# A change to a kernel

A Trainium2 kernel in raw Bass. Each change is traced through the code before it is run; then its result is given, and at the end why.

## The inputs

From the reference program:

~~~python
kernel_name = 'mk_metaformer_d2_conv_nchw128_r4_d44d09'
~~~

The reference program's inputs, by name, type and shape:

~~~text
x: float32 [8, 32, 24, 24]
L0_conv_W_trans: float32 [96, 32]
L0_ffn_gate_w: float32 [16, 32]
L0_ffn_gate_b: float32 [16]
L0_ffn_weight1: float32 [16, 33, 128]
L0_ffn_weight2: float32 [16, 129, 32]
L1_conv_Wconv: float32 [32, 32]
L1_conv_bconv: float32 [32]
L1_conv_Wa: float32 [81, 81]
L1_conv_ba: float32 [81]
L1_conv_Wb: float32 [81, 81]
L1_conv_bb: float32 [81]
L1_conv_Wc: float32 [81, 81]
L1_conv_bc: float32 [81]
L1_ffn_ffn_w1: float32 [33, 19, 32, 128]
L1_ffn_ffn_b1: float32 [33, 19, 128]
L1_ffn_ffn_w2: float32 [33, 19, 128, 32]
L1_ffn_ffn_b2: float32 [33, 19, 32]
L1_ffn_wq: float32 [33, 19, 32, 32]
L1_ffn_wk: float32 [33, 19, 32, 32]
L1_ffn_wv: float32 [33, 19, 32, 32]
L1_ffn_wo: float32 [33, 19, 32, 32]
L1_ffn_attn_mask: bool [33, 19]
L1_ffn_ffn_mask: bool [33, 19]
~~~

## The kernel

This version passes the check below. Parts that the changes do not touch are left out, as marked.

~~~python
from contextlib import ExitStack
import concourse.bass as bass
import numpy as np
from concourse import mybir
B, C, HH, WW = 8, 32, 24, 24
S = HH * WW
P = 128
TB = P // C
T = B // TB
HS = S // 2
HEADS, HD, NBR = 4, C // 4, 9
PW = WW + 2
QS = S // 4
TRI = 3
E_, H1, K_ = 16, 128, 8
SC_, NCH = 96, S // 96
FULL, TAIL = S // P, S % P
R, NP = 9, 3
R2, NPT = R * R, NP * NP
RV = HH // NP
V2 = RV * RV
BAND = NP * V2
GRP = P // NPT
NGRP = -(-B * C // GRP)
GW = GRP * NPT
ALL = NGRP - 1
END = B * C - ALL * GRP
GW_END = END * NPT
NB_, NOPS = 33, 19
# ... lines 30 to 71 left out
def metaformer(nc, x, L0_conv_W_trans, L0_ffn_gate_w, L0_ffn_gate_b, L0_ffn_weight1, L0_ffn_weight2,
# ... lines 73 to 78 left out
    with ctx:
        def sb(name, shape, dt=f32):
            return ctx.enter_context(nc.sbuf_tensor(name, shape, dt))
        def sem(name):
            return ctx.enter_context(nc.semaphore(name))
        cst = sb("cst", [P, NCST])
        def con(name, rows=P, first=0):
            return cst[first:first + rows, OFF[name][0]:OFF[name][1]]
        idn = con("idn")
        prods = sb("prods", [P, T, NBR + 1, S])
        x_in = prods[:, :, NBR, :]
        xs = [None] + [sb(f"x{i}", [P, T, S]) for i in (1, 2, 3)]
        sq = sb("sq", [P, T, S])
        xc = sb("xc", [P, T, S])
        std = sb("std", [P, QS])
        rstd = sb("rstd", [P, QS])
# ... lines 95 to 105 left out
        attn = sb("attn", [P, NBR, QS])
        smax2 = sb("smax2", [P, 2, QS])
        smax = sb("smax", [P, QS])
        srec = sb("srec", [P, QS])
# ... lines 110 to 116 stand in the diff
        ntop = sb("ntop", [P, 1])
        psum_ = sb("psum_", [P, 1])
        prec = sb("prec", [P, 1])
        yT = sb("yT", [P, FULL + 1, T, P])
        pickT = sb("pickT", [P, FULL + 1, P])
        pool_bd = sb("pool_bd", [P, TB, TB * B])
        ew1 = sb("ew1", [P, TB, H1])
        eb1 = sb("eb1", [E_, H1])
        ew2 = sb("ew2", [P, E_, 2, C])
        eb2 = sb("eb2", [E_, 2, C])
        ew2_sum = sb("ew2_sum", [P, E_])
        eb2_sum = sb("eb2_sum", [E_, 1])
        hid_x = sb("hid_x", [H1, E_, 32])
        eout_bd = sb("eout_bd", [P, 2, B, C])
# ... lines 131 to 142 left out
        x3b = sb("x3b", [P, T, S])
        fw1 = sb("fw1", [P, H1])
        fw2 = sb("fw2", [H1, C])
        fb1 = sb("fb1", [H1, 1])
        fb2 = sb("fb2", [P, 1])
        fb2_row = sb("fb2_row", [1, C])
        one = sb("one", [1, 1])
        tok_h = sb("tok_h", [H1, 1])
        token = sb("token", [1, C])
        relu_h = prods[:, 0, 0:B, :]
# ... lines 153 to 158 left out
        both = sb("both", [1, NB_ * NOPS])
# ... lines 160 to 185 left out
        PS = ctx.enter_context(nc.psum_tensor("PS", [P, 8, 512], f32))
        x_ld = [sem(f"x_ld{i}") for i in range(3)]
        c0_in, c1_in, c2_in, gb_ld, w_ld, wconv_ld, ew_ld, mask_ld, out_st = (
            sem(n) for n in ("c0_in", "c1_in", "c2_in", "gb_ld", "w_ld", "wconv_ld", "ew_ld", "mask_ld", "out_st"))
        border0, sq_set, eps_set, bd_zero, xT_ones, code_st = (
            sem(n) for n in ("border0", "sq_set", "eps_set", "bd_zero", "xT_ones", "code_st"))
        wT_done, wT_copied, mab_done, mab_copied = (
            sem(n) for n in ("wT_done", "wT_copied", "mab_done", "mab_copied"))
        xc_rdy, xc_copied, sq_rdy, var_rdy, std_rdy, rstd_rdy, rwide_rdy, y_rdy = (
            sem(n) for n in ("xc_rdy", "xc_copied", "sq_rdy", "var_rdy", "std_rdy", "rstd_rdy", "rwide_rdy", "y_rdy"))
        qkv_done, qkv_rdy, prod_rdy, gprod_rdy, score_rdy, smax_rdy, sdiff_rdy, sexp_rdy, ssum_rdy = (
            sem(n) for n in ("qkv_done", "qkv_rdy", "prod_rdy", "gprod_rdy", "score_rdy", "smax_rdy", "sdiff_rdy", "sexp_rdy",
                             "ssum_rdy"))
        srec_rdy, norm_dve, norm_pool, spread_rdy, tap_rdy, padd_rdy, vadd_rdy = (
# ... lines 200 to 208 stand in the diff
        eo_done, eobd_rdy, scat_done, ewc_sum, ewc_rdy, scat_copied = (
            sem(n) for n in ("eo_done", "eobd_rdy", "scat_done", "ewc_sum", "ewc_rdy", "scat_copied"))
        pT_done, xT_rdy, u_done, u_rdy, gram_done, gram_rdy, cval_rdy, yv_done, yv_rdy, back_done = (
            sem(n) for n in ("pT_done", "xT_rdy", "u_done", "u_rdy", "gram_done", "gram_rdy", "cval_rdy", "yv_done",
                             "yv_rdy", "back_done"))
        late_rdy, next_rdy, h_upd, row_done, ctl_step, ctrl_rdy, fw_ld, aw_ld = (
# ... lines 215 to 234 stand in the diff
            return a.rearrange("p (r i c j) -> p i j r c", r=RV, i=NP, c=RV)[:, i, :, :, :]
        def band(first, i):
            return PS[:, first + i // 2, (i % 2) * BAND:(i % 2 + 1) * BAND].rearrange("p (j r c) -> p j r c", j=NP, r=RV)
# ... lines 238 to 245 left out
        QKV = [(0, 0, 0), (1, 0, 2), (0, 1, 4), (1, 1, 6), (2, 0, 0), (2, 1, 4)]
# ... lines 247 to 252 left out
        GROUPS = T * NBR // TRI
        def ring(p):
            return RING[p % len(RING)]
        def taps(a, t, q, dy):
# ... lines 257 to 272 stand in the diff
        FW_DMAS = 16 * 2
        ADVE_R = 1 + B * ADVE_B
        def pool_src(j, e):
            a = PS[j * C:(j + 1) * C, 3, 0:T * E_ * TB].rearrange("c (t g e b) -> c e b g t", t=T, b=TB, e=TB)
# ... lines 277 to 283 left out
        def hid_cells():
            a = hid_x[:, 0, 0:B]
            return bass.AP(a.tensor, a.offset, [a.ap[0], [TB * 32, TB], [32 + B, TB], [1, B]])
        def flat2(a):
            return a.rearrange("p (g s) -> p g s", g=2)
        x_sem = (None, x1_rdy, x2_rdy, x3_rdy)
        y_sem = (y_rdy, y_rdy, y_rdy, h_upd)
        def pair(i):
            return min(2, NPT - 2 * i)
# ... lines 293 to 300 left out
        def wait_for(eng, signal, value):
            eng.wait_ge(signal, value)
            if not isinstance(value, int):
                eng.sem_inc(waited, 1)
# ... lines 305 to 314 left out
        def _(sp):
# ... lines 316 to 326 left out
            for i, (w, b) in enumerate(((L1_conv_Wa, L1_conv_ba), (L1_conv_Wb, L1_conv_bb), (L1_conv_Wc, L1_conv_bc))):
                dst = (wa, wb, wc)[i]
# ... lines 329 to 372 left out
        def _(pool):
# ... lines 374 to 456 left out
            nc.gpsimd.tensor_tensor(bits, bits, rowc[:, :], ALU.add).then_inc(code_st, 1)
            pool.wait_ge(code_st, 5)
            nc.gpsimd.tensor_scalar(bits, bits, -float(NONE), None, ALU.add).then_inc(code_st, 1)
            pool.wait_ge(code_st, 6)
            nc.gpsimd.tensor_tensor(bits, bits, anyf[:, :], ALU.mult).then_inc(code_st, 1)
            pool.wait_ge(code_st, 7)
            nc.gpsimd.tensor_scalar(bits, bits, float(NONE), None, ALU.add).then_inc(code_st, 1)
            x2_sum()
            for t in range(T):
                pool.wait_ge(h_upd, t + 1)
# ... lines 467 to 469 left out
        def _(pe):
            def keep_clock(n, bank):
                for i in range(n):
                    nc.tensor.matmul(PS[:, bank, 0:HS], sq[:, 0, 0:P], sq[:, 0, 0:HS], start=True, stop=True)
# ... lines 474 to 478 left out
            def variances(i):
                mean = con("mean").rearrange("p (t m) -> p t m", t=T)
                for t in range(T):
                    for q in range(4):
                        if q % 2 == 0:
                            pe.wait_ge(sq_rdy, 2 * (T * i + t) + q // 2 + 1)
                        last = nc.tensor.matmul(PS[32 * q:32 * q + 32, VB[i], 0:QS], mean[:, t, :], sq[:, t, q * QS:(q + 1) * QS],
                                                start=(t == 0), stop=(t == T - 1), skip_group_check=True)
                last.then_inc(var_rdy, 1)
                if i != 2:
# ... lines 489 to 499 stand in the diff
                variances(i)
                widen(i)
            pe.wait_ge(sq_set, 1)
            keep_clock(3, 7)
# ... lines 504 to 507 left out
            pe.wait_ge(xc_copied, 1)
            nc.tensor.transpose(PS[0:C, 0, WT:WT + 96], w_nat[:, :], idn[0:96, 0:96])
            nc.tensor.transpose(PS[0:C, 0, WG:WG + E_], gw_nat[:, :], idn[0:E_, 0:E_])
            nc.tensor.transpose(PS[0:C, 0, WG + E_:WG + E_ + C], wc_nat[:, :], idn[0:C, 0:C]).then_inc(wT_done, 1)
# ... lines 512 to 514 left out
            def qkv_product(i):
                w, t, bank = QKV[i]
# ... lines 517 to 519 left out
                if i == 1:
                    pe.wait_ge(xc_copied, T)
# ... lines 522 to 552 left out
            def sums(m):
                pe.wait_ge(sexp_rdy, m + 1)
                for n in range(m * TRI, (m + 1) * TRI):
                    last = nc.tensor.matmul(PS[:, SUM_BANK, 0:QS], idn, att[:, n, :], start=(n == 0), stop=(n == NBR - 1),
                                            skip_group_check=True)
                if m == NBR // TRI - 1:
                    last.then_inc(ssum_rdy, 1)
# ... lines 560 to 567 left out
            def spreads(g):
                t, m = divmod(g, NBR // TRI)
                pe.wait_ge(*((norm_dve, 1) if m == 0 else (norm_pool, m)))
                for h in range(2):
                    if g >= 2 or g + h == 2:
                        pe.wait_ge(tap_rdy, 4 * g - 2)
                    for q in (2 * h, 2 * h + 1):
                        last = nc.tensor.matmul(PS[:, ring(2 * g + h)[q % 2], 0:TRI * QS], band_of(t, q),
                                                attn[32 * q:32 * q + 32, m * TRI:(m + 1) * TRI, :], start=True, stop=True)
# ... lines 577 to 587 stand in the diff
            add_tap(2)
            spreads(2)
            pe.wait_ge(padd_rdy, 1)
# ... lines 591 to 606 left out
            pe.wait_ge(padd_rdy, 8)
            add_tap(15)
            pe.wait_ge(vadd_rdy, 1)
# ... lines 610 to 615 stand in the diff
                for g in range(2):
                    last = nc.tensor.matmul(PS[:, g, 0:HS], gate_bd[:, t, :], cut(y, t)[:, g, :],
                                            start=(t == 0), stop=(t == T - 1), skip_group_check=True)
            last.then_inc(logit_done, 1)
            for c in range(FULL + 1):
                w = P if c < FULL else TAIL
                for t in range(T):
                    last = nc.tensor.transpose(PS[0:w, 4 + c // 2, ((c % 2) * T + t) * P:((c % 2) * T + t + 1) * P],
# ... lines 624 to 634 stand in the diff
            pe.wait_ge(yT_rdy, 3)
            for t in range(T):
                for c in range(FULL + 1):
                    w = P if c < FULL else TAIL
                    pe.wait_ge(pickT_rdy, 1 + c // FULL)
                    last = nc.tensor.matmul(PS[:, 3, 64 * t:64 * t + 64], yT[0:w, c, t, :],
# ... lines 641 to 650 stand in the diff
                                            patches(pick, i), start=(kind == 0), stop=True, skip_group_check=True)
                    if kind == 1 and i > 0:
                        last.then_inc(xc_rdy, 1)
# ... lines 654 to 676 stand in the diff
            pe.wait_ge(eobd_rdy, 1)
            scatter(0, 1)
            scatter(1, 1)
            variances(2)
            pe.wait_ge(eobd_rdy, 2)
            pe.wait_ge(xc_copied, 2 * T + 1)
            scatter(0, 0)
            widen(2)
            pe.wait_ge(xc_copied, 2 * T + 2)
            scatter(1, 0)
            def pixels_out(i):
                if i < T:
                    pe.wait_ge(scat_copied, i + 1)
# ... lines 690 to 702 stand in the diff
            for i in range(1, PAIRS):
                pixels_out(i)
                mab_product(i - 1)
# ... lines 706 to 737 left out
            yv_quad(0)
            gram_quad(3)
            yv_quad(1)
# ... lines 741 to 746 stand in the diff
                for p in range(NPT):
                    last = nc.tensor.transpose(PS[:, BACK_BANK[t] + p // 6, (p % 6) * V2:(p % 6 + 1) * V2],
                                               yv3[:, p, t * P:(t + 1) * P], idn[0:V2, 0:V2])
                last.then_inc(back_done, 1)
            def first_token(h_, bank):
                nc.tensor.transpose(PS[0:1, bank, 0:C], h_[0:C, 0, 0:1], idn[0:C, 0:C]).then_inc(row_done, 1)
            pe.wait_ge(x3_rdy, 1)
            first_token(xs[3], 6)
            for t in range(T):
                centre(3, xs[3], t)
            variances(3)
            pe.wait_ge(ctl_step, 2)
            cr = pe.alloc_register("pe_code")
# ... lines 760 to 793 stand in the diff
            keep_clock(1, 1)
            pe.wait_ge(xc_copied, 4 * T)
            with pe.While(lambda: pe.snap(cr) < NONE):
                c_ = pe.snap(cr, min_val=0, max_val=4 * NB_ * NOPS - 1)
                with pe.If((c_ & 2) > 0):
                    na = pe.snap(runs_a, min_val=0, max_val=NB_)
                    wait_for(pe, aw_ld, na * 64 + 64)
# ... lines 801 to 829 left out
                    pe.reg_add(runs_a, runs_a, 1)
                with pe.If((c_ & 1) > 0):
                    na = pe.snap(runs_a, min_val=0, max_val=NB_)
# ... lines 833 to 847 stand in the diff
                with pe.If((c_ & 1) < 1):
                    na = pe.snap(runs_a, min_val=0, max_val=NB_)
                    nf = pe.snap(runs_f, min_val=0, max_val=NB_)
                    wait_for(pe, h_upd, na * T + nf * T + T)
# ... lines 852 to 857 left out
        def _(act):
            act.dma_start(cst[:, 0:OFF["mean"][0]], consts[:, 0:OFF["mean"][0]]).then_inc(c0_in, 16)
            act.dma_start(x_in[:, 1, :], x[TB:B].rearrange("b c h w -> (b c) (h w)")).then_inc(x_ld[2], 16)
            def layernorm(i, eps):
# ... lines 862 to 866 left out
                def keep(t):
# ... lines 868 to 873 left out
                    last.then_inc(xc_copied, 1)
# ... lines 875 to 887 left out
            def qkv_out(i):
                w, t, bank = QKV[i]
                act.wait_ge(qkv_done, i + 1)
                src = PS[:, bank:bank + 2, 0:HS]
                if w == 0:
                    nc.scalar.copy(cut(q_sb, t), src).then_inc(qkv_rdy, 1)
                else:
                    nc.scalar.copy(inner((kpad, vpad)[w - 1], t), rows24(src)).then_inc(qkv_rdy, 1)
# ... lines 896 to 900 left out
            nc.scalar.copy(wcT[0:V2 + 1, :].rearrange("k (r c) -> k r c", r=RV),
                           PS[0:V2 + 1, 7, P:P + R2].rearrange("k (r c) -> k r c", r=R)[:, 0:RV, 0:RV]).then_inc(mab_copied, 1)
            qkv_out(5)
            for m in range(NBR // TRI):
                act.wait_ge(sdiff_rdy, m + 1)
                nc.scalar.activation(att[:, m * TRI:(m + 1) * TRI, :], att[:, m * TRI:(m + 1) * TRI, :], ACT.Exp,
                                     scale=HD ** -0.5).then_inc(sexp_rdy, 1)
# ... lines 908 to 910 left out
            act.wait_ge(logit_done, 1)
            act.wait_ge(gb_ld, 16)
            nc.scalar.activation(logit[:, :].rearrange("p (g s) -> p g s", g=2), PS[:, 0:2, 0:HS], ACT.Identity,
                                 bias=gb[:, :]).then_inc(logit_rdy, 1)
# ... lines 915 to 920 stand in the diff
                nc.scalar.copy(yT[0:w, c:c + n, :, :].rearrange("k c t p -> k (c t p)"), PS[0:w, 4 + c // 2, 0:n * T * P]).then_inc(yT_rdy, 1)
            load_table(ACT.Gelu)
            act.wait_ge(pool_done, 1)
            act.wait_ge(border0, 1)
            for j in (2, 3):
                for e in range(TB):
# ... lines 927 to 933 stand in the diff
                act.wait_ge(scat_done, t + 1)
                for g in range(2):
                    src, px = piece(2, t, g)
                    last = nc.scalar.copy(xs[2][:, t, px], src)
                last.then_inc(scat_copied, 1)
            act.wait_ge(x1_half, 1)
# ... lines 940 to 946 stand in the diff
                g0, n = QUADS[k]
                act.wait_ge(gram_done, k + 1)
                full = n if g0 + n < NGRP else n - 1
                last = nc.scalar.copy(cval[:, g0:g0 + full, :],
# ... lines 951 to 977 left out
            with act.While(lambda: act.snap(cr) < NONE):
                c_ = act.snap(cr, min_val=0, max_val=4 * NB_ * NOPS - 1)
                with act.If((c_ & 2) > 0):
                    na = act.snap(runs_a, min_val=0, max_val=NB_)
                    with act.Fori(0, B) as b:
                        with act.Fori(0, NCH) as i:
                            wait_for(act, at_dve, na * ADVE_R + 1 + b * ADVE_B + 2 + i * ADVE_I + 3)
                            nc.scalar.activation(prow[:, :].rearrange("p (g s) -> p g s", g=2), PS[0:SC_, 0:2, 0:HS], ACT.Exp,
                                                 scale=C ** -0.5, bias=nmax[:, 1:2], accum_out=rsum[:, :]).then_inc(at_act, 1)
                    act.reg_add(runs_a, runs_a, 1)
                with act.If((c_ & 1) > 0):
# ... lines 989 to 1002 stand in the diff
                        nc.scalar.activation(h[:, t, 2 * BAND:S], PS[:, Z_BANK[t] + 1, 0:BAND], ACT.Identity,
                                             bias=fb2[:, :]).then_inc(h_upd, 1)
                    act.reg_add(runs_f, runs_f, 1)
# ... lines 1006 to 1009 left out
        def _(dve):
# ... lines 1011 to 1016 left out
            def layernorm(i, dst):
                dve.wait_ge(std_rdy, i + 1)
                nc.vector.reciprocal(rstd[:, :], std[:, :]).then_inc(rstd_rdy, 1)
                if i == 0:
                    for j in range(TB):
                        rows = slice(j * C, (j + 1) * C)
                        nc.vector.tensor_copy(gate_cols(j), PS[0:C, 0, WG:WG + E_].unsqueeze(1).to_broadcast([C, T, E_]))
                        last = nc.vector.tensor_copy(conv_bd[rows, j * C:(j + 1) * C], PS[0:C, 0, WG + E_:WG + E_ + C])
                    last.then_inc(wT_copied, 1)
# ... lines 1026 to 1032 stand in the diff
                    dy, dx = divmod(n, 3)
                    if n == 0:
                        dve.wait_ge(qkv_rdy, 2 * t + 2)
                    nc.vector.tensor_tensor(prods[:, t, n, :].rearrange("p (g r c) -> p g r c", g=2, c=WW),
                                            rows24(half(t, Q_BANK, 4)),
                                            kpad[:, t, dy:dy + HH, dx:dx + WW].rearrange("p (g r) c -> p g r c", g=2),
                                            ALU.mult).then_inc(prod_rdy, 1)
# ... lines 1040 to 1048 left out
            for m in range(NBR // TRI):
                nc.vector.tensor_tensor(att[:, m * TRI:(m + 1) * TRI, :], PS[:, SCORE[m], 0:TRI * QS].rearrange("p (m s) -> p m s", s=QS),
                                        smax[:, :].unsqueeze(1).to_broadcast(part), ALU.subtract).then_inc(sdiff_rdy, 1)
            dve.wait_ge(ssum_rdy, 1)
            nc.vector.reciprocal(srec[:, :], PS[:, SUM_BANK, 0:QS]).then_inc(srec_rdy, 1)
            dve.wait_ge(srec_rdy, 1)
            nc.vector.tensor_tensor(attn[:, 0:TRI, :], att[:, 0:TRI, :], srec[:, :].unsqueeze(1).to_broadcast(part),
                                    ALU.mult).then_inc(norm_dve, 1)
            dve.wait_ge(qkv_rdy, 6)
            for g in range(GROUPS):
                t, m = divmod(g, NBR // TRI)
                for q in range(4):
                    if q % 2 == 0:
                        dve.wait_ge(spread_rdy, 2 * g + q // 2 + 1)
                    nc.vector.tensor_tensor(
                        prods[:, t, m * TRI:(m + 1) * TRI, q * QS:(q + 1) * QS].rearrange("p n (r c) -> p n r c", c=WW),
                        PS[:, ring(2 * g + q // 2)[q % 2], 0:TRI * QS].rearrange("p (n r c) -> p n r c", n=TRI, c=WW),
                        taps(vpad, t, q, m), ALU.mult).then_inc(tap_rdy, 1)
# ... lines 1067 to 1072 stand in the diff
            dve.wait_ge(ewc_sum, 2)
# ... lines 1074 to 1096 stand in the diff
                for e in range(TB):
                    last = nc.vector.tensor_copy(pool_dst(j, e), pool_src(j, e))
# ... lines 1099 to 1113 stand in the diff
                nc.vector.tensor_tensor(tail(xT[0:V2, :], i).rearrange("k (p j) -> k p j", p=n), cells[:, :, ALL * GRP:],
                                        bc_rows[:, ALL * GRP:].unsqueeze(1).to_broadcast([V2, n, END]), ALU.add).then_inc(xT_rdy, 1)
            for k, (g0, n) in enumerate(QUADS):
# ... lines 1117 to 1138 left out
            def choose(n, token, after=()):
# ... lines 1140 to 1144 left out
                nc.vector.max(rmax[:, :], token).then_inc(ctl_step, 1)
                wait_for(dve, ctl_step, base + 1)
                nc.vector.max_index(ridx[:, :], rmax[:, :], token).then_inc(ctl_step, 1)
# ... lines 1148 to 1151 left out
                nc.vector.tensor_scalar(hot[:, :], con("iop", 1), opf[:, :], None, ALU.is_equal).then_inc(ctl_step, 1)
                between(4)
                wait_for(dve, ctl_step, base + 4)
                nc.vector.tensor_tensor(csel[:, :, :], code[:, :, :], hot[:, :].unsqueeze(1).to_broadcast([1, NB_, NOPS]),
                                        ALU.mult).then_inc(ctl_step, 1)
                between(5)
                wait_for(dve, ctl_step, base + 5)
                nc.vector.tensor_reduce(cand[:, :], csel[:, :, :], AX.X, ALU.add).then_inc(ctl_step, 1)
# ... lines 1160 to 1162 left out
            def strike_out(n):
                wait_for(dve, next_rdy, n + 1)
                nc.vector.tensor_scalar(late[:, :], con("istep", 1), nextf[:, :], float(NONE), ALU.is_le, ALU.mult).then_inc(late_rdy, 1)
                wait_for(dve, late_rdy, 2 * n + 1)
                nc.vector.tensor_tensor(code[:, :, :], code[:, :, :], late[:, :].unsqueeze(2).to_broadcast([1, NB_, NOPS]),
                                        ALU.add).then_inc(late_rdy, 1)
                wait_for(dve, late_rdy, 2 * n + 2)
            dve.sem_inc(fw_free, 1)
            dve.wait_ge(row_done, 1)
            choose(0, PS[0:1, 6, 0:NOPS])
            strike_out(0)
# ... lines 1174 to 1187 stand in the diff
                last.then_inc(fin_rdy, 1)
            with dve.While(lambda: dve.snap(cr) < NONE):
                c_ = dve.snap(cr, min_val=0, max_val=4 * NB_ * NOPS - 1)
                with dve.If((c_ & 2) > 0):
                    na = dve.snap(runs_a, min_val=0, max_val=NB_)
                    wait_for(dve, h_upd, na * T + dve.snap(runs_f, min_val=0, max_val=NB_) * T + T)
# ... lines 1194 to 1196 left out
                    with dve.Fori(0, B) as b:
# ... lines 1198 to 1205 left out
                        with dve.Fori(0, NCH) as i:
# ... lines 1207 to 1211 left out
                            nc.vector.tensor_reduce(nmax[:, 0:1], PS[0:SC_, 0:2, 0:HS], AX.XY, ALU.max, negate=True).then_inc(at_dve, 1)
                            wait_for(dve, at_dve, di + 2)
                            nc.vector.tensor_scalar(nmax[:, 1:2], nmax[:, 0:1], C ** -0.5, None, ALU.mult).then_inc(at_dve, 1)
                            wait_for(dve, at_act, (na * B + b) * AACT_B + i + 1)
                            nc.vector.reciprocal(rrec[:, :], rsum[:, :]).then_inc(at_dve, 1)
                            wait_for(dve, at_dve, di + 4)
                            nc.vector.tensor_scalar(arow[:, :], prow[:, :], rrec[:, :], None, ALU.mult).then_inc(at_dve, 1)
                            wait_for(dve, at_pe, pi + 2)
                            nc.vector.tensor_copy(aT[:, :, :].rearrange("k (g c) q -> k g (c q)", g=2), PS[0:SC_, 2:4, 0:HS]).then_inc(at_dve, 1)
# ... lines 1221 to 1223 left out
                        nc.vector.tensor_copy(h0[:, bass.ds(b, 1), :].rearrange("c b (g s) -> c (b g) s", g=2), PS[0:C, 6:8, 0:HS]).then_inc(at_dve, 1)
                    dve.wait_ge(fin_rdy, T)
                    wait_for(dve, at_dve, na * ADVE_R + ADVE_R)
                    for j in range(TB):
                        last = nc.vector.tensor_copy(h[j * C:(j + 1) * C, :, :], h0[:, j::TB, :])
                    last.then_inc(h_upd, T)
                    dve.reg_add(runs_a, runs_a, 1)
# ... lines 1231 to 1243 stand in the diff
                    for t in range(T):
                        result(t, nf)
                    dve.reg_add(runs_f, runs_f, 1)
# ... lines 1247 to 1256 left out
                wait_for(dve, h_upd, T * (dve.snap(runs_a, min_val=0, max_val=NB_) + dve.snap(runs_f, min_val=0, max_val=NB_)) + T)
# ... lines 1258 to 1280 left out
~~~

## The check

Each version is built for the chip and then run in the instruction-level simulator with its race detector on. The run must end, and the outputs must be finite and agree with the reference within bounds. A version can fail by a data race, a semaphore race, a deadlock, NaN or inf, wrong values, a read of memory that it has not written, or a refusal by the build. The simulator fills memory that was never written with NaN and refuses most reads of bytes that still belong to an earlier tile.

## Change 1, to the kernel above

~~~diff
--- before.py
+++ after.py
@@ -110,7 +110,7 @@
         gb = sb("gb", [P, 1])
         logit = sb("logit", [P, S])
         rest = sb("rest", [P, S])
-        ismine = sb("ismine", [P, S])
+        share = sb("share", [P, P])
         prob = sb("prob", [P, S])
         pick = sb("pick", [P, S])
         top8 = sb("top8", [P, K_])
@@ -200,9 +200,9 @@
             sem(n) for n in ("srec_rdy", "norm_dve", "norm_pool", "spread_rdy", "tap_rdy", "padd_rdy", "vadd_rdy"))
         x1_part, x1_half, x1_rdy, x2_rdy, x3_rdy = (
             sem(n) for n in ("x1_part", "x1_half", "x1_rdy", "x2_rdy", "x3_rdy"))
-        logit_done, logit_rdy, yT_done, yT_rdy, top_rdy, ntop_rdy, rest_rdy, mine_rdy, prob_rdy, prec_rdy = (
+        logit_done, logit_rdy, yT_done, yT_rdy, top_rdy, ntop_rdy, rest_rdy, share_rdy, prob_rdy, prec_rdy = (
             sem(n) for n in ("logit_done", "logit_rdy", "yT_done", "yT_rdy", "top_rdy", "ntop_rdy", "rest_rdy",
-                             "mine_rdy", "prob_rdy", "prec_rdy"))
+                             "share_rdy", "prob_rdy", "prec_rdy"))
         pick_rdy, pickT_done, pickT_rdy, pool_done, pool_dve, pool_act, hid_done, hid_rdy = (
             sem(n) for n in ("pick_rdy", "pickT_done", "pickT_rdy", "pool_done", "pool_dve", "pool_act", "hid_done",
                              "hid_rdy"))
@@ -215,20 +215,30 @@
             sem(n) for n in ("late_rdy", "next_rdy", "h_upd", "row_done", "ctl_step", "ctrl_rdy", "fw_ld", "aw_ld"))
         fw1_ld, fb1_ld, fb2_ld, x3b_rdy, fw_free, z_done, fin_rdy = (
             sem(n) for n in ("fw1_ld", "fb1_ld", "fb2_ld", "x3b_rdy", "fw_free", "z_done", "fin_rdy"))
-        f1_even, f1_odd, relu_even, relu_odd, tok1_done, tok_relu, tok_done, tok_rdy, pool_steps = (
-            sem(n) for n in ("f1_even", "f1_odd", "relu_even", "relu_odd", "tok1_done", "tok_relu", "tok_done", "tok_rdy",
+        f1_done, relu_act, relu_dve, tok1_done, tok_relu, tok_done, tok_rdy, pool_steps = (
+            sem(n) for n in ("f1_done", "relu_act", "relu_dve", "tok1_done", "tok_relu", "tok_done", "tok_rdy",
                              "pool_steps"))
-        waited = sem("waited")
+        waited, wide_first = sem("waited"), sem("wide_first")
         at_pe, at_dve, at_act = (sem(n) for n in ("at_pe", "at_dve", "at_act"))
         def half(t, first=0, step=2):
             return PS[:, first + step * t:first + step * t + 2, 0:HS]
         def quarters(a, t):
             return a[:, t, 0:S].rearrange("p (q s) -> p q s", q=4)
-        def wide(t, first):
-            return PS[:, first:first + 4, t * QS:(t + 1) * QS]
+        def wide(i, t):
+            if i == 3:
+                return PS[:, VB[i] + 2 * t:VB[i] + 2 * t + 2, 0:HS].rearrange("p b (q s) -> p b q s", q=2)
+            return PS[:, VB[i]:VB[i] + 4, t * QS:(t + 1) * QS]
+        def wide_out(i, t, q):
+            if i == 3:
+                return PS[:, VB[i] + 2 * t + q // 2, (q % 2) * QS:(q % 2 + 1) * QS]
+            return PS[:, VB[i] + q, t * QS:(t + 1) * QS]
+        def wide_of(i, a, t):
+            if i == 3:
+                return a[:, t, 0:S].rearrange("p (b q s) -> p b q s", b=2, q=2)
+            return quarters(a, t)
         def band_of(t, q):
             return cst[32 * q:32 * q + 32, OFF["heads"][0] + P * t:OFF["heads"][0] + P * (t + 1)]
-        XB, VB = ((0, 2), (2, 0), (4, 6), (0, 2)), (4, 4, 0, 4)
+        XB, VB = ((0, 2), (2, 0), (0, 6), (0, 2)), (4, 4, 2, 4)
         def cut(a, t):
             return a[:, t, 0:S].rearrange("p (g s) -> p g s", g=2)
         def patches(a, i):
@@ -257,16 +267,19 @@
             v = a[:, t, 6 * q + dy:6 * q + dy + 6, 0:WW]
             return bass.AP(v.tensor, v.offset, [v.ap[0], [1, TRI], [PW, 6], [1, WW]])
         QUADS = [(g, min(4, NGRP - g)) for g in range(0, NGRP, 4)]
-        GRAM_BANK = [4, 5, 6, 7, 0]
-        CVAL_BANK = [1, 2, 3, 4, 5]
-        YV_BANK = [1, 2, 3, 6, 7]
+        GRAM_BANK = [0, 1, 2, 3, 4]
+        CVAL_BANK = [5, 6, 7, 0, 1]
+        YV_BANK = [5, 6, 7, 2, 3]
         BACK_BANK = [0, 4]
-        PICK_BANK = (7, 0)
+        PICK_BANK = (7, 2)
         PROB_BANK = 2
-        SLOT = ((0, 2), (4, 6))
+        HID_BANK, EOUT_BANK = 4, 5
+        SLOT = (0, 4)
         Z_BANK = (0, 6)
-        TOK = (5, HS)
-        NPAIR = B // 2
+        WIDE_ORDER = ([(t, q) for t in range(T) for q in range(4)],
+                      [(0, 0), (0, 2), (1, 1), (1, 3), (0, 1), (0, 3), (1, 0), (1, 2)])
+        TOK = (4, 0)
+        NHALF = 2 * T
         PAIRS = -(-NPT // 2)
         APE_I, ADVE_I, AACT_I = 3, 7, 1
         APE_B, ADVE_B, AACT_B = 2 + NCH * APE_I, 3 + NCH * ADVE_I, NCH * AACT_I
@@ -489,11 +502,17 @@
                     keep_clock(2, VB[i] + 1)
             def widen(i):
                 pe.wait_ge(rstd_rdy, i + 1)
-                for t in range(T):
-                    for q in range(4):
-                        last = nc.tensor.matmul(PS[:, VB[i] + q, t * QS:(t + 1) * QS], band_of(t, q), rstd[32 * q:32 * q + 32, :],
+                for k, (t, q) in enumerate(WIDE_ORDER[i == 3]):
+                    if i == 3 and k == 2 * T:
+                        pe.wait_ge(wide_first, 1)
+                    last = nc.tensor.matmul(wide_out(i, t, q), band_of(t, q), rstd[32 * q:32 * q + 32, :],
                                                 start=True, stop=True, skip_group_check=True)
+                    if i == 3 and k == 2 * T - 1:
+                        last.then_inc(wide_first, 1)
                 last.then_inc(rwide_rdy, 1)
+                if i < 2:
+                    pe.wait_ge(xc_copied, T * i + 1)
+                    keep_clock(1, XB[i][0] + 1)
             def layernorm(i, src):
                 for t in range(T):
                     centre(i, src, t)
@@ -577,11 +596,10 @@
                     last.then_inc(spread_rdy, 1)
             pe.wait_ge(mab_copied, 1)
             keep_clock(3, SUM_BANK)
-            sums(0)
-            pe.wait_ge(sdiff_rdy, 2)
+            for m in range(NBR // TRI):
+                sums(m)
             add_in(0, x_in[:, 0, :], first=True)
-            sums(1)
-            sums(2)
+            keep_clock(1, ring(0)[0])
             spreads(0)
             spreads(1)
             pe.wait_ge(tap_rdy, 4)
@@ -610,6 +628,10 @@
             add_tap(14, last=True)
             variances(1)
             widen(1)
+            def preload(t):
+                for i in range(NP):
+                    nc.tensor.matmul(band(XB[2][t], i), idn, patches(xc[:, t, :], i), start=(i % 2 == 0), stop=False,
+                                     skip_group_check=True)
             for t in range(T):
                 pe.wait_ge(xc_copied, 2 * T)
                 pe.wait_ge(y_rdy, T + t + 1)
@@ -624,11 +646,15 @@
                                                y[:, t, c * P:c * P + w], idn)
                 if c % 2 or c == FULL:
                     last.then_inc(yT_done, 1)
-            keep_clock(6, 7)
+            pe.wait_ge(logit_rdy, 1)
+            preload(0)
+            keep_clock(3, 7)
             pe.wait_ge(pick_rdy, 1)
+            pe.wait_ge(share_rdy, 1)
             for c in range(FULL + 1):
                 w = P if c < FULL else TAIL
-                last = nc.tensor.transpose(PS[0:w, PICK_BANK[c // FULL], (c % FULL) * P:(c % FULL + 1) * P], pick[:, c * P:c * P + w], idn)
+                last = nc.tensor.matmul(PS[0:w, PICK_BANK[c // FULL], (c % FULL) * P:(c % FULL + 1) * P], pick[:, c * P:c * P + w],
+                                        share[:, :], start=True, stop=True, skip_group_check=True)
                 if c >= FULL - 1:
                     last.then_inc(pickT_done, 1)
             keep_clock(1, 3)
@@ -641,10 +667,6 @@
                                             pickT[0:w, c, :].rearrange("k (e t b) -> k t e b", t=T, b=TB)[:, t, :, :],
                                             start=(c == 0), stop=(c == FULL))
             last.then_inc(pool_done, 1)
-            def preload(t):
-                for i in range(NP):
-                    nc.tensor.matmul(band(XB[2][t], i), idn, patches(xc[:, t, :], i), start=(i % 2 == 0), stop=False,
-                                     skip_group_check=True)
             def scatter(t, kind):
                 for i in range(NP):
                     last = nc.tensor.matmul(band(XB[2][t], i), eout_bd[:, kind, TB * t:TB * (t + 1), :].rearrange("p b c -> p (b c)"),
@@ -654,23 +676,23 @@
                 if kind == 0:
                     last.then_inc(scat_done, 1)
             pe.wait_ge(ew_ld, 16 * 7)
-            nc.tensor.matmul(PS[:, 0, 0:P], eb1[:, :], con("ebias", E_), start=True, stop=False, skip_group_check=True)
-            preload(0)
+            nc.tensor.matmul(PS[:, HID_BANK, 0:P], eb1[:, :], con("ebias", E_), start=True, stop=False, skip_group_check=True)
+            preload(1)
             pe.wait_ge(pool_dve, 1)
             pe.wait_ge(pool_act, 1)
             for g in range(TB):
-                last = nc.tensor.matmul(PS[:, 0, 32 * g:32 * g + 32], ew1[:, g, :], pool_bd[:, g, :],
+                last = nc.tensor.matmul(PS[:, HID_BANK, 32 * g:32 * g + 32], ew1[:, g, :], pool_bd[:, g, :],
                                         start=False, stop=(g == TB - 1), skip_group_check=True)
             last.then_inc(hid_done, 1)
             pe.wait_ge(ewc_rdy, 2)
-            nc.tensor.matmul(PS[:, 1, 0:2 * C], con("ebias", E_), eb2[:, :, :].rearrange("e k c -> e (k c)"), start=True, stop=False,
+            nc.tensor.matmul(PS[:, EOUT_BANK, 0:2 * C], con("ebias", E_), eb2[:, :, :].rearrange("e k c -> e (k c)"), start=True, stop=False,
                              skip_group_check=True)
-            preload(1)
+            keep_clock(1, 3)
             pe.wait_ge(hid_rdy, 1)
             for k in range(TB):
                 for g in range(TB):
                     e = g * TB + k
-                    last = nc.tensor.matmul(PS[32 * g:32 * g + 32, 1, 0:2 * C], hid_x[:, e, :], ew2[:, e, :, :].rearrange("h k c -> h (k c)"),
+                    last = nc.tensor.matmul(PS[32 * g:32 * g + 32, EOUT_BANK, 0:2 * C], hid_x[:, e, :], ew2[:, e, :, :].rearrange("h k c -> h (k c)"),
                                             start=False, stop=(k == TB - 1), skip_group_check=True)
             last.then_inc(eo_done, 1)
             keep_clock(1, 2)
@@ -690,13 +712,13 @@
                 for t in range(T):
                     pe.wait_ge(y_rdy, 2 * T + t + 1)
                     for p in range(2 * i, min(2 * i + 2, NPT)):
-                        last = nc.tensor.matmul(PS[0:V2, (4 + i) % 8, ((p % 2) * T + t) * P:((p % 2) * T + t + 1) * P],
+                        last = nc.tensor.matmul(PS[0:V2, i, ((p % 2) * T + t) * P:((p % 2) * T + t + 1) * P],
                                                 y[:, t, p * V2:(p + 1) * V2], conv_bd[:, :],
                                                 start=True, stop=True, skip_group_check=True)
                 last.then_inc(pT_done, 1)
             def mab_product(i):
                 pe.wait_ge(xT_rdy, i + 1)
-                n, bank = pair(i) * GRP * ALL, (1 + i) % 8
+                n, bank = pair(i) * GRP * ALL, (5 + i) % 8
                 nc.tensor.matmul(PS[:, bank, 0:n], mab[:, :], runs(xT, i), start=True, stop=True)
                 nc.tensor.matmul(PS[:, bank, n:n + pair(i) * END], mab[:, :], tail(xT, i), start=True, stop=True).then_inc(u_done, 1)
             pixels_out(0)
@@ -741,6 +763,7 @@
             gram_quad(4)
             for k in (2, 3, 4):
                 yv_quad(k)
+            keep_clock(1, 1)
             pe.wait_ge(yv_rdy, 5)
             yv3 = yvT[:, :].rearrange("k (p b) -> k p b", p=NPT)
             for t in range(T):
@@ -760,34 +783,31 @@
             pe.wait_ge(ctrl_rdy, 1)
             pe.reg_load(cr, ctrl[0:1, 0:1])
             widen(3)
-            def hidden(p, na, nf):
-                t, j0 = divmod(2 * p, TB)
-                if p == 0:
+            def hidden(k, na, nf):
+                t, g = divmod(k, 2)
+                if k == 0:
                     wait_for(pe, h_upd, na * T + nf * T + 1)
                 else:
                     wait_for(pe, h_upd, na * T + nf * T + T)
-                if p == 1:
+                if k == 1:
                     wait_for(pe, tok_rdy, nf + 1)
-                if p >= 2:
-                    wait_for(pe, relu_even, nf * NPAIR + p - 1)
-                    wait_for(pe, relu_odd, nf * NPAIR + p - 1)
-                for g in range(2):
-                    for j in (j0, j0 + 1):
-                        last = nc.tensor.matmul(PS[:, SLOT[p % 2][j % 2] + g, 0:HS], fw1[j * C:(j + 1) * C, :],
-                                                cut(h, t)[j * C:(j + 1) * C, g, :], start=True, stop=True)
-                        if g == 1:
-                            last.then_inc((f1_even, f1_odd)[j % 2], 1)
+                if k >= 2:
+                    wait_for(pe, relu_act, nf * NHALF + k - 1)
+                    wait_for(pe, relu_dve, nf * NHALF + k - 1)
+                for j in range(TB):
+                    last = nc.tensor.matmul(PS[:, SLOT[k % 2] + j, 0:HS], fw1[j * C:(j + 1) * C, :],
+                                            cut(h, t)[j * C:(j + 1) * C, g, :], start=True, stop=True)
+                last.then_inc(f1_done, 1)
             def second(t, nf):
-                wait_for(pe, relu_even, nf * NPAIR + 2 * t + 2)
-                wait_for(pe, relu_odd, nf * NPAIR + 2 * t + 2)
-                if t == 0:
-                    wait_for(pe, relu_even, nf * NPAIR + 3)
+                wait_for(pe, relu_act, nf * NHALF + 3 + t)
+                wait_for(pe, relu_dve, nf * NHALF + 2 + 2 * t)
                 for i in range(NP):
                     for j in range(TB):
                         last = nc.tensor.matmul(PS[j * C:(j + 1) * C, Z_BANK[t] + i // 2, (i % 2) * BAND:(i % 2 + 1) * BAND], fw2[:, :],
                                                 relu_h[:, t * TB + j, i * BAND:(i + 1) * BAND], start=True, stop=True,
                                                 skip_group_check=True)
-                last.then_inc(z_done, 1)
+                    if i > 0:
+                        last.then_inc(z_done, 1)
             runs_a, runs_f, steps = (pe.alloc_register(n) for n in ("pe_a", "pe_f", "pe_s"))
             for r in (runs_a, runs_f, steps):
                 pe.reg_mov(r, 0)
@@ -833,15 +853,15 @@
                     nf = pe.snap(runs_f, min_val=0, max_val=NB_)
                     bank, col = TOK
                     wait_for(pe, fw1_ld, nf * 16 + 16)
+                    wait_for(pe, h_upd, na * T + nf * T + 1)
+                    nc.tensor.matmul(PS[:, bank, col:col + 1], fw1[0:C, :], h[0:C, 0, 0:1], start=True, stop=True).then_inc(tok1_done, 1)
                     hidden(0, na, nf)
-                    wait_for(pe, h_upd, na * T + nf * T + T)
-                    nc.tensor.matmul(PS[:, bank, col:col + 1], fw1[0:C, :], h[0:C, 0, 0:1], start=True, stop=True).then_inc(tok1_done, 1)
                     wait_for(pe, fw_ld, nf * FW_DMAS + FW_DMAS)
                     wait_for(pe, tok_relu, nf + 1)
                     nc.tensor.matmul(PS[0:1, bank, col:col + C], tok_h[:, :], fw2[:, :], start=True, stop=False)
                     nc.tensor.matmul(PS[0:1, bank, col:col + C], one[:, :], fb2_row[:, :], start=False, stop=True).then_inc(tok_done, 1)
-                    for p in range(1, NPAIR):
-                        hidden(p, na, nf)
+                    for k in range(1, NHALF):
+                        hidden(k, na, nf)
                     second(0, nf)
                     second(1, nf)
                     pe.reg_add(runs_f, runs_f, 1)
@@ -915,6 +935,8 @@
             act.wait_ge(ntop_rdy, 1)
             nc.scalar.activation(half(0, PROB_BANK), flat2(logit[:, :]), ACT.Exp, bias=ntop[:, :],
                                  accum_out=psum_[:, :]).then_inc(prob_rdy, 1)
+            act.wait_ge(prec_rdy, 1)
+            nc.scalar.activation(share[:, :], idn, ACT.Copy, scale=prec[:, :]).then_inc(share_rdy, 1)
             for c in range(0, FULL + 1, 2):
                 act.wait_ge(yT_done, c // 2 + 1)
                 n, w = (2, P) if c < FULL else (1, TAIL)
@@ -927,7 +949,7 @@
                     last = nc.scalar.copy(pool_dst(j, e), pool_src(j, e))
             last.then_inc(pool_act, 1)
             act.wait_ge(hid_done, 1)
-            nc.scalar.activation(hid_cells(), PS[:, 0, 0:P].rearrange("p (g e b) -> p g e b", g=TB, e=TB), ACT.Gelu).then_inc(hid_rdy, 1)
+            nc.scalar.activation(hid_cells(), PS[:, HID_BANK, 0:P].rearrange("p (g e b) -> p g e b", g=TB, e=TB), ACT.Gelu).then_inc(hid_rdy, 1)
             load_table(ACT.Sqrt)
             layernorm(2, eps6)
             for t in range(T):
@@ -940,7 +962,7 @@
             act.wait_ge(x1_rdy, 1)
             for i in range(PAIRS):
                 act.wait_ge(u_done, i + 1)
-                n, bank = pair(i) * GRP * ALL, (1 + i) % 8
+                n, bank = pair(i) * GRP * ALL, (5 + i) % 8
                 nc.scalar.copy(runs(uT, i), PS[:, bank, 0:n].rearrange("k (g q) -> k g q", g=ALL))
                 nc.scalar.copy(tail(uT, i), PS[:, bank, n:n + pair(i) * END]).then_inc(u_rdy, 1)
             def cval_quad(k):
@@ -989,14 +1011,19 @@
                     nf = act.snap(runs_f, min_val=0, max_val=NB_)
                     load_table(ACT.Relu)
                     wait_for(act, fb1_ld, nf * 16 + 16)
-                    for p in range(NPAIR):
-                        wait_for(act, f1_even, nf * NPAIR + p + 1)
-                        nc.scalar.activation(relu_h[:, 2 * p, :].rearrange("p (g s) -> p g s", g=2),
-                                             half(0, SLOT[p % 2][0]), ACT.Relu, bias=fb1[:, :]).then_inc(relu_even, 1)
-                        if p in (1, 2):
-                            if p == 1:
-                                wait_for(act, fb2_ld, nf * 16 + 16)
-                            nc.scalar.activation(x3b[:, p - 1, :], xs[3][:, p - 1, :], ACT.Identity, bias=fb2[:, :]).then_inc(x3b_rdy, 1)
+                    bank, col = TOK
+                    wait_for(act, tok1_done, nf + 1)
+                    nc.scalar.activation(tok_h[:, :], PS[:, bank, col:col + 1], ACT.Relu, bias=fb1[:, :]).then_inc(tok_relu, 1)
+                    wait_for(act, tok_done, nf + 1)
+                    nc.scalar.copy(token[:, :], PS[0:1, bank, col:col + C]).then_inc(tok_rdy, 1)
+                    for k in range(NHALF):
+                        t, g = divmod(k, 2)
+                        wait_for(act, f1_done, nf * NHALF + k + 1)
+                        nc.scalar.activation(relu_h[:, t * TB:t * TB + 2, g * HS:(g + 1) * HS], half(0, SLOT[k % 2]),
+                                             ACT.Relu, bias=fb1[:, :]).then_inc(relu_act, 1)
+                    wait_for(act, fb2_ld, nf * 16 + 16)
+                    for t in range(T):
+                        nc.scalar.activation(x3b[:, t, :], xs[3][:, t, :], ACT.Identity, bias=fb2[:, :]).then_inc(x3b_rdy, 1)
                     for t in range(T):
                         wait_for(act, fin_rdy, T + T * act.snap(steps, min_val=0, max_val=NB_) + t + 1)
                         nc.scalar.activation(h[:, t, 0:2 * BAND], PS[:, Z_BANK[t], 0:2 * BAND], ACT.Identity, bias=fb2[:, :])
@@ -1026,7 +1053,7 @@
                 dve.wait_ge(rwide_rdy, i + 1)
                 for t in range(T):
                     dve.wait_ge(xc_copied, T * i + t + 1)
-                    nc.vector.tensor_tensor(quarters(dst, t), wide(t, VB[i]), quarters(xc, t), ALU.mult).then_inc(y_sem[i], 1)
+                    nc.vector.tensor_tensor(wide_of(i, dst, t), wide(i, t), wide_of(i, xc, t), ALU.mult).then_inc(y_sem[i], 1)
             layernorm(0, y)
             for t in range(T):
                 for n in range(NDVE):
@@ -1067,6 +1094,20 @@
             dve.wait_ge(tap_rdy, 4 * GROUPS)
             nc.vector.tensor_tensor(prods[:, 1, 5, :], prods[:, 1, 5, :], prods[:, 1, 8, :], ALU.add).then_inc(vadd_rdy, 1)
             layernorm(1, y)
+            dve.wait_ge(logit_rdy, 1)
+            nc.vector.max(top8[:, :], logit[:, :]).then_inc(top_rdy, 1)
+            dve.wait_ge(top_rdy, 1)
+            nc.vector.tensor_scalar(ntop[:, :], top8[:, 0:1], -1.0, None, ALU.mult).then_inc(ntop_rdy, 1)
+            nc.vector.match_replace(rest[:, :], top8[:, :], logit[:, :], -3e38).then_inc(rest_rdy, 1)
+            dve.wait_ge(rest_rdy, 1)
+            dve.wait_ge(prob_rdy, 1)
+            nc.vector.reciprocal(prec[:, :], psum_[:, :]).then_inc(prec_rdy, 1)
+            nc.vector.scalar_tensor_tensor(flat2(pick[:, :]), flat2(rest[:, :]), -3e38, half(0, PROB_BANK),
+                                           ALU.is_le, ALU.mult).then_inc(pick_rdy, 1)
+            for i, (n, w) in enumerate(((FULL, P), (1, TAIL))):
+                dve.wait_ge(pickT_done, i + 1)
+                nc.vector.tensor_copy(pickT[0:w, FULL * i:FULL * i + n, :].rearrange("k c p -> k (c p)"),
+                                      PS[0:w, PICK_BANK[i], 0:n * P]).then_inc(pickT_rdy, 1)
             dve.wait_ge(ew_ld, 16 * 7)
             for w, total, rows in ((ew2[:, :, :, :], ew2_sum, P), (eb2[:, :, :].unsqueeze(1), eb2_sum, E_)):
                 nc.vector.tensor_reduce(total[:, :], w[:, :, 0, :], AX.X, ALU.add).then_inc(ewc_sum, 1)
@@ -1074,23 +1115,6 @@
             for w, total, rows in ((ew2[:, :, :, :], ew2_sum, P), (eb2[:, :, :].unsqueeze(1), eb2_sum, E_)):
                 nc.vector.scalar_tensor_tensor(w[:, :, 1, :], total[:, :].unsqueeze(2).to_broadcast([rows, total.shape[1], C]), -1.0 / C,
                                                w[:, :, 0, :], ALU.mult, ALU.add).then_inc(ewc_rdy, 1)
-            dve.wait_ge(logit_rdy, 1)
-            nc.vector.max(top8[:, :], logit[:, :]).then_inc(top_rdy, 1)
-            dve.wait_ge(top_rdy, 1)
-            nc.vector.tensor_scalar(ntop[:, :], top8[:, 0:1], -1.0, None, ALU.mult).then_inc(ntop_rdy, 1)
-            nc.vector.match_replace(rest[:, :], top8[:, :], logit[:, :], -3e38).then_inc(rest_rdy, 1)
-            dve.wait_ge(rest_rdy, 1)
-            nc.vector.tensor_scalar(ismine[:, :], rest[:, :], -3e38, None, ALU.is_le).then_inc(mine_rdy, 1)
-            dve.wait_ge(prob_rdy, 1)
-            nc.vector.reciprocal(prec[:, :], psum_[:, :]).then_inc(prec_rdy, 1)
-            dve.wait_ge(prec_rdy, 1)
-            dve.wait_ge(mine_rdy, 1)
-            nc.vector.scalar_tensor_tensor(flat2(pick[:, :]), half(0, PROB_BANK), prec[:, :], flat2(ismine[:, :]),
-                                           ALU.mult, ALU.mult).then_inc(pick_rdy, 1)
-            for i, (n, w) in enumerate(((FULL, P), (1, TAIL))):
-                dve.wait_ge(pickT_done, i + 1)
-                nc.vector.tensor_copy(pickT[0:w, FULL * i:FULL * i + n, :].rearrange("k c p -> k (c p)"),
-                                      PS[0:w, PICK_BANK[i], 0:n * P]).then_inc(pickT_rdy, 1)
             dve.wait_ge(border0, 1)
             dve.wait_ge(pool_done, 1)
             for j in (0, 1):
@@ -1099,15 +1123,16 @@
             last.then_inc(pool_dve, 1)
             dve.wait_ge(eo_done, 1)
             for kind in (1, 0):
-                nc.vector.tensor_tensor(eout_bd[:, kind, :, :], PS[:, 1, kind * C:(kind + 1) * C].unsqueeze(1).to_broadcast([P, B, C]),
-                                        con("own").unsqueeze(2).to_broadcast([P, B, C]), ALU.mult).then_inc(eobd_rdy, 1)
+                nc.vector.scalar_tensor_tensor(eout_bd[:, kind, :, :],
+                                               PS[:, EOUT_BANK, kind * C:(kind + 1) * C].unsqueeze(1).to_broadcast([P, B, C]), prec[:, :],
+                                               con("own").unsqueeze(2).to_broadcast([P, B, C]), ALU.mult, ALU.mult).then_inc(eobd_rdy, 1)
             layernorm(2, y)
             dve.wait_ge(wconv_ld, 16 * 7)
             dve.wait_ge(xT_ones, 3)
             for i in range(5):
                 dve.wait_ge(pT_done, i + 1)
                 n = pair(i)
-                cells = PS[0:V2, (4 + i) % 8, 0:n * B * C].rearrange("k (p b) -> k p b", p=n)
+                cells = PS[0:V2, i, 0:n * B * C].rearrange("k (p b) -> k p b", p=n)
                 nc.vector.tensor_tensor(by_patch(xT[0:V2, :], i), cells[:, :, 0:ALL * GRP].rearrange("k p (g j) -> k p g j", j=GRP),
                                         bc_rows[:, 0:ALL * GRP].rearrange("k (g j) -> k g j", j=GRP).unsqueeze(1)
                                         .to_broadcast([V2, n, ALL, GRP]), ALU.add)
@@ -1174,14 +1199,15 @@
             layernorm(3, h)
             dve.wait_ge(ctrl_rdy, 1)
             dve.reg_load(cr, ctrl[0:1, 0:1])
-            def relu(p, nf):
-                wait_for(dve, f1_odd, nf * NPAIR + p + 1)
-                nc.vector.tensor_scalar(relu_h[:, 2 * p + 1, :].rearrange("p (g s) -> p g s", g=2), half(0, SLOT[p % 2][1]),
-                                        fb1[:, :], 0.0, ALU.add, ALU.max).then_inc(relu_odd, 1)
+            def relu(k, nf):
+                t, g = divmod(k, 2)
+                wait_for(dve, f1_done, nf * NHALF + k + 1)
+                nc.vector.tensor_scalar(relu_h[:, t * TB + 2:t * TB + 4, g * HS:(g + 1) * HS], half(0, SLOT[k % 2] + 2),
+                                        fb1[:, :], 0.0, ALU.add, ALU.max).then_inc(relu_dve, 1)
             def result(t, nf):
                 wait_for(dve, x3b_rdy, nf * T + t + 1)
-                wait_for(dve, z_done, nf * T + t + 1)
                 for i in range(NP):
+                    wait_for(dve, z_done, 2 * (nf * T + t) + (1, 1, 2)[i])
                     px = slice(i * BAND, (i + 1) * BAND)
                     last = nc.vector.tensor_tensor(patches(y[:, t, :], i), band(Z_BANK[t], i),
                                                    x3b[:, t, px].rearrange("p (j r c) -> p j r c", j=NP, r=RV), ALU.add)
@@ -1231,13 +1257,8 @@
                 with dve.If((c_ & 1) > 0):
                     nf = dve.snap(runs_f, min_val=0, max_val=NB_)
                     st = dve.snap(steps, min_val=0, max_val=NB_)
-                    bank, col = TOK
                     wait_for(dve, fb1_ld, nf * 16 + 16)
-                    wait_for(dve, tok1_done, nf + 1)
-                    nc.vector.tensor_scalar(tok_h[:, :], PS[:, bank, col:col + 1], fb1[:, :], 0.0, ALU.add, ALU.max).then_inc(tok_relu, 1)
                     relu(0, nf)
-                    wait_for(dve, tok_done, nf + 1)
-                    nc.vector.tensor_copy(token[:, :], PS[0:1, bank, col:col + C]).then_inc(tok_rdy, 1)
                     wait_for(dve, tok_rdy, nf + 1)
                     choose(st + 1, token[:, 0:NOPS], after={2: lambda: relu(1, nf), 4: lambda: relu(2, nf), 5: lambda: relu(3, nf)})
                     dve.wait_ge(fin_rdy, T)
~~~

### Trace

1. Hunks in order.
- `ismine` becomes `share` [P, P]; `mine_rdy` becomes `share_rdy`.
- `f1_*`/`relu_*` are renamed, `wide_first` is added. `wide`, `wide_out` and `wide_of` give layer 3 its own layout.
- `XB[2]`=(0,6) and `VB[2]`=2. The GRAM/CVAL/YV, PICK, HID, EOUT, SLOT and TOK banks move.
- `widen` gets an order, one wait and a `keep_clock`.
- The attention sums are reordered. `preload(0)` moves up. pickT becomes a matmul with `share`.
- pT uses bank i, u uses (5+i)%8. A `keep_clock(1, 1)` comes before `yv_rdy`.
- The FFN is split by (t, g) halves. The token work moves to ACT. `z_done` counts 2 per t. ACT writes `share`.
- DVE runs top-k before the weight sums, and `eout_bd` takes `prec`.

2. Sizes: T=2, TB=4, HS=288, QS=144, BAND=192, NPT=9, PAIRS=5, NHALF=4. SBUF shrinks, since `share` has 128 columns where `ismine` had 576. Four semaphores leave the FFN set, three enter, and `wide_first` makes the count equal.

3. `widen(i)`, i<2. After the matmuls PE waits for `xc_copied` T*i+1 and writes bank `XB[i][0]+1`: bank 1 for i=0, bank 3 for i=1. The t=0 centred values lived there, and `xc_copied` 1 or 3 says they were copied. The squares were awaited in `variances` through `sq_rdy`. For i=0 the weight transposes share only bank 0. No reader of bank 1 or 3 is left in the printed lines.

4. `widen(3)`. Do two row tiles meet in one bank? The first four are (0,0)→bank 4, (0,2)→5, (1,1)→6, (1,3)→7, on row tiles 0,2,1,3. `wide_first` then separates (0,1)→4, (0,3)→5, (1,0)→6, (1,2)→7, on row tiles 1,3,0,2. The Trainium skill's PSUM page makes software order different row tiles in one bank. The wait does so, and matmuls complete in program order, so one increment suffices. The columns `(q%2)*QS` match `wide(3, t)` and `wide_of`. Bank 6 held the first token, whose readers `max` and `max_index` finish by `pe.wait_ge(ctl_step, 2)`.

5. Attention sums. `sums(2)` waits for `sexp_rdy` 3, which implies `sdiff_rdy` 3, so the removed wait for 2 is covered before `add_in(0, ...)`. The new `keep_clock(1, ring(0)[0])` comes before the `norm_dve` wait. Could that bank be SUM_BANK, which DVE is then reading for `srec`? RING and SUM_BANK are in left-out lines, so this stays unverified. The score banks are already read.

6. Router. DVE runs max, waits for `top_rdy`, computes `ntop` and match_replace, waits for `rest_rdy` and `prob_rdy`, writes `prec`, then `pick = (rest <= -3e38) * prob`. The operands are one SBUF and one PSUM tensor, which is legal. ACT waits for `prec_rdy` before `share = idn*prec`; a per-partition scale is an ACTIVATE operand. PE waits for `pick_rdy` and `share_rdy`. The result is pick[p,s]*prec[p], the old pickT. For the scatter, `pick` lacks `prec`, and `eout_bd` supplies it on the contracted partition. The algebra agrees.

7. DVE reads `prec` in the `eout_bd` op without waiting on `prec_rdy` itself. The chain is `prec_rdy` → ACT → `share_rdy` → PE → `pickT_done` → DVE wait, so the write has completed.

8. Does moving `share` ahead of the yT copies form a cycle? ACT needs `prec_rdy`, DVE needs `prob_rdy`, and ACT has already issued the prob op. PE needs only `logit_rdy`, then `pick_rdy` and `share_rdy`, and waits for `yT_rdy` later. The weight sums on DVE precede `pool_dve`, and PE wants `ewc_rdy` only after it. No cycle appears.

9. Banks from logits to scatter.
- `preload(0)` writes 0,1 after `logit_rdy`, when ACT has read them.
- pickT goes to 7 and 2; prob in 2,3 was read by `pick_rdy`.
- Pool goes to 3. HID 4 and EOUT 5 follow `yT_rdy` 3.
- `preload(1)` writes 6,7: bank 6 was read by `yT_rdy` 3, bank 7 by `pickT_rdy` 1.
- `keep_clock(1, 3)` follows `pool_dve` and `pool_act`.
- `keep_clock(1, 2)` follows `pickT_rdy` 2.

Does a start flag clear preload bits in 0,1 before scatter kind 1? The matmuls between go to 7,2,3,4,5,6 only. After `preload(1)` nothing printed touches 6,7. The accumulation holds.

10. `variances(2)` uses bank 2. `widen(2)` uses 2–5 after `eobd_rdy` 2 (bank 5 read), with bank 4 read by Gelu.

11. Patch stage. pT i=0 goes to bank 0 after `scat_copied` 1; i=1 to bank 1 after `scat_copied` 2; i=2..4 to banks 2..4 after `y_rdy` 6. u banks are 5,6,7,0,1: `mab_product(0)` follows `pixels_out(1)`, `mab_product(3)` waits for `xT_rdy` 4, so pT 0 was read. ACT and DVE indices match. GRAM, CVAL and YV are the old lists plus 4 mod 8, so their mutual overlaps are unchanged. The quad bodies are left out. `keep_clock(1, 1)` comes after the last YV product; CVAL 4 sits in bank 1, and that product consumes `cval`. Its explicit wait is not printed.

12. FFN start. The token matmul writes bank 4 after one `h_upd`. Is wide bank 4 still read? DVE's t=0 read covers banks 4,5 and precedes that increment; t=1 reads 6,7. `hidden(0)` takes banks 0..3, one per row tile. ACT: `tok1_done` → `tok_h` → `tok_relu` → PE → `tok_done` → `token` → `tok_rdy`. `hidden(1)` (banks 4..7) waits for `tok_rdy` and h_upd T. DVE keeps `wait_for(dve, tok_rdy, nf + 1)` before `choose`.

13. Middle and last trips. `hidden(2)` needs one relu from each engine, `hidden(3)` two. `second(0)` waits for `relu_act` 3 and `relu_dve` 2: inputs k=0,1 are ready, and banks 0,1 were read at k=2 by ACT. DVE may still read 2,3, which are other banks. `second(1)` waits for 4 and 4, so banks 6,7 were read by DVE at k=3 and all inputs are written.

14. `z_done` is incremented at i=1 and i=2, giving 2(nf*T+t)+1 and +2. `result` waits (1,1,2): bank 0 is complete before its read, while PE may write bank 1. Other waits on `z_done` could stand in left-out lines only.

15. Next step: `hidden(0)` overwrites banks 0,1 after `h_upd`, which follows ACT's h write, which follows `fin_rdy` from DVE's read. `token` is rewritten only after that `fin_rdy`, and `choose` precedes `result`. x3b now follows the four relus; DVE's result waits for it, and inside their loop ACT's relus wait only for `f1_done`. No loop of waits forms.

16. Weighing: no printed line yields a fault. The riskiest new access is the early bank 4 token matmul, closed by the h_upd wait with the bank-per-t layout of `wide(3, t)`. The remaining doubt is `keep_clock(1, ring(0)[0])` against SUM_BANK. The forecast is a pass.

Verdict before the run: it passes the check (chance of passing: 80 in 100).

### Result

The version passed the check. It also gave the right result on a Trainium2 chip.

## Why change 1 passed

A near version failed with a data race:

~~~text
PsumBankConflict: PSUM bank conflict (core 0): DVE READ(PS) and the earlier PE WRITE(PS) both use PSUM bank 0, partitions 0-31, and nothing orders them: the earlier instruction is PE instruction #436 and engine DVE is only synchronized with PE instructions through #435.
Prior Instruction I-1023 :  PE Matmult out=[dt.float32@PS_set+192:[[4096, 32], [1, 192]]] in=[dt.float32@prods_set+192:[[11520, 128], [1, 192]], dt.float32@fw2_set:[[32, 128], [1, 32]]] start_tensor_calc=True stop_tensor_calc=True tile_size=(128, 32) tile_position=(0, 0) 
[cut]
~~~

From that version to this one:

~~~diff
--- before.py
+++ after.py
@@ -504,10 +504,10 @@
                 pe.wait_ge(rstd_rdy, i + 1)
                 for k, (t, q) in enumerate(WIDE_ORDER[i == 3]):
-                        if i == 3 and k == 2 * T:
-                            pe.wait_ge(wide_first, 1)
-                        last = nc.tensor.matmul(wide_out(i, t, q), band_of(t, q), rstd[32 * q:32 * q + 32, :],
+                    if i == 3 and k == 2 * T:
+                        pe.wait_ge(wide_first, 1)
+                    last = nc.tensor.matmul(wide_out(i, t, q), band_of(t, q), rstd[32 * q:32 * q + 32, :],
                                                 start=True, stop=True, skip_group_check=True)
-                        if i == 3 and k == 2 * T - 1:
-                            last.then_inc(wide_first, 1)
+                    if i == 3 and k == 2 * T - 1:
+                        last.then_inc(wide_first, 1)
                 last.then_inc(rwide_rdy, 1)
                 if i < 2:
@@ -807,5 +807,6 @@
                                                 relu_h[:, t * TB + j, i * BAND:(i + 1) * BAND], start=True, stop=True,
                                                 skip_group_check=True)
-                    last.then_inc(z_done, 1)
+                    if i > 0:
+                        last.then_inc(z_done, 1)
             runs_a, runs_f, steps = (pe.alloc_register(n) for n in ("pe_a", "pe_f", "pe_s"))
             for r in (runs_a, runs_f, steps):
@@ -1207,5 +1208,5 @@
                 wait_for(dve, x3b_rdy, nf * T + t + 1)
                 for i in range(NP):
-                    wait_for(dve, z_done, (nf * T + t) * NP + i + 1)
+                    wait_for(dve, z_done, 2 * (nf * T + t) + (1, 1, 2)[i])
                     px = slice(i * BAND, (i + 1) * BAND)
                     last = nc.vector.tensor_tensor(patches(y[:, t, :], i), band(Z_BANK[t], i),
~~~

The place where it could most easily have broken is DVE reading a finished band while PE still writes the other band of that bank. `second` puts band `i` in `Z_BANK[t] + i // 2`, so for t=0 bands 0 and 1 share bank 0 and band 2 has bank 1.

This version increments `z_done` only under `if i > 0:`, and `result` waits for `2 * (nf * T + t) + (1, 1, 2)[i]`. The first count therefore comes after band 1, so both bands of bank 0 are written before DVE reads either. The second count covers band 2 in the next bank.

The near version incremented after every `i`, and `result` waited for `(nf * T + t) * NP + i + 1`. DVE could read band 0 once the band 0 products were done. The message names PE instruction #436, a write at `PS_set+192` with 192 columns, from `fw2` at tile position (0, 0): that is i=1, j=0, t=0. DVE is synchronized only through #435, likely the last band 0 product. The DVE read is likely band 0, since the message does not print it.

The deciding rule is in the message and in the Trainium skill's page on PSUM: accesses by two engines must be ordered per bank and quadrant, even at disjoint columns. The re-indentation in `widen` changes no behaviour.

The trace in hindsight. The forecast was right. Step 14 decided it: recounted, `z_done` rises to 2(nf*T+t)+1 after i=1 and to +2 after i=2, and the waits (1, 1, 2) match banks Z, Z, Z+1. Step 13 closes the other side, the overwrite of banks 0, 1, 6 and 7 by `second`. Step 1 miscounts: `widen` gains two waits, on `wide_first` and on `xc_copied`, and steps 3 and 4 treat both.

Step 16 ranked the early token matmul as riskiest, while the near version broke at the place of step 14. Step 5 rested on left-out lines for RING and SUM_BANK, and step 11 on the left-out quad bodies. The pass shows that the simulator found no conflict at either place. The chip run gave the right result but does not prove those orders.

To carry over. When a producer's semaphore is split into finer counts so that another engine can read PSUM earlier, map each piece to its bank and quadrant, and let the count rise only after the last write to the bank and quadrant that the reader is about to open, except for later writes that themselves wait for the reader.
